# A change to a kernel

A Trainium2 kernel in raw Bass for eight cores. Each change is traced through the code before it is run; then its result is given, and at the end why.

## The inputs

From the reference program:

~~~python
kernel_name = 'mk_decoder_preln_d1_seqx_r4_3db0e2'
~~~

The reference program's inputs, by name, type and shape, before any split over the cores:

~~~text
x: float32 [8, 512, 512]
ctx_2048: float32 [8, 64, 512]
itok_BxS_0_1023: int32 [8, 512]
L0_attn_wq: float32 [512, 512]
L0_attn_wk: float32 [512, 256]
L0_attn_wv: float32 [512, 256]
L0_attn_wo: float32 [512, 512]
L0_xattn_W_kvc: float32 [512, 128]
L0_xattn_W_dq: float32 [512, 192]
L0_xattn_W_uq: float32 [192, 2048]
L0_xattn_W_qr: float32 [192, 1024]
L0_xattn_W_uk: float32 [128, 2048]
L0_xattn_W_kr: float32 [128, 64]
L0_xattn_W_uv: float32 [128, 2048]
L0_xattn_W_o: float32 [2048, 512]
L0_ffn_w_gate: float32 [2048, 512]
L0_ffn_w_up: float32 [2048, 512]
L0_ffn_w_down: float32 [512, 2048]
~~~

## The kernel

This version passes the check below. Parts that the changes do not touch are left out, as marked.

~~~python
from contextlib import ExitStack
import concourse.bass as bass
from concourse import mybir
P = 128
F32 = mybir.dt.float32
F32R = mybir.dt.float32r
BF16 = mybir.dt.bfloat16
F8 = mybir.dt.float8e4
I32 = mybir.dt.int32
ALU = mybir.AluOpType
ACT = mybir.ActivationFunctionType
AX = mybir.AxisListType
NCORES = 8
S, D = 512, 512
NT, KC = S // P, D // P
# ... lines 16 to 18 left out
LATENT = (slice(0, P), slice(P, QC))
F = 2048
FC, FG = F // P, F // 512
EPS = 1e-5
NEG = -1e30
MAGIC = 12582912.0
SELF_SCALE = float(HD) ** -0.5
X_SCALE = float(P + R) ** -0.5
C512 = float(D) ** -0.5
C2048 = float(F) ** -0.5
STACKED = 6 * 16
MAX_JOBS = [(4 * (n // 8) + 2 * (n % 2), n % 8 // 2, 2 + 2 * (n % 3)) for n in range(32)]
BESIDE = [("values", 0, 0), ("values", 0, 1), ("values", 1, 0), ("values", 1, 1),
          ("keys", 0, 0, 0), ("keys", 0, 0, 1), ("keys", 0, 1, 0), ("keys", 0, 1, 1),
          ("keys", 1, 0, 0), ("keys", 1, 0, 1), ("keys", 1, 1, 0), ("keys", 1, 1, 1),
          ("vT", 0, 0), ("vT", 0, 1), ("vT", 1, 0), ("vT", 1, 1),
          ("values", 2, 0), ("values", 2, 1), ("values", 3, 0), ("values", 3, 1),
          ("warm", 0), ("none",), ("outputs", 0), ("warm", 1), ("outputs", 1), ("warm", 0), ("warm", 0),
          ("outputs", 2), ("warm", 1), ("outputs", 3), ("warm", 0), ("warm", 0)]
OUTPUTS_AT = [2, 6, 10, 14]
SUMS_AT = [3, 7, 11]
SIGNS_AT = [23, 26, 29]
MAXIMA_AT = 2
WEIGHED = [6, 0, 6, 0]
TOTAL_BANK = [7, 0, 5]
FRONT_BANK = [7, 6, 0, 7]
GATE_BANK = [1, 3, 1, 3]
UP_BANK = [2, 4, 2, 4]
HIDDEN_BANK = [5, 6, 5, 6]
DOWN_T_BANK = [[0, 7], [1, 3], [2, 4], [5, 6]]
DOWN_BANK = [0, 7, 0, 7]
SEMAPHORES = """
x_in0 x_in1 x_in2 x_in3 in_ident in_ctx in_wk in_wq in_wv in_rope in_wuk in_wuqT0 in_wuqT1 in_wuv in_wox0 in_wox1 in_wox2 in_wox3
in_wox4 in_wox5 in_wox6 in_wox7
in_iota in_seg in_wo in_wdq in_wqr0 in_wqr1 in_rope_x in_had in_ffn0 in_ffn1 in_ffn2 in_ffn3 stack0a stack0b stack1a stack1b stack2a stack2b rows_in store
const_ones xq_hi xq_lo wq_hi wq_lo wq_lo2 kd_zero ident_b mv rstd xn xt_ps xt proj v_ps vw rope_m rope_c rope_h rope_l
kv_ps kv kr_ps kr kd kT_ps kT vT_ps vT ak_ps ak ak_twice vo_ps vo
signs magic wabs wtot_ps wtot scaled gated ternary downed
smax_ps smax nms nmt_ps nmt st_ps probs low_sum high_sum pv den at wo_ps x1
dq_ps qc qc_lo wqr_hi wqr_lo ak_hi ak_lo vp_hi vp_lo xr_ps xcs sc_ps masked centred xexp xden xprob pt_ps ptx ptx_lo xo_ps x2 maskt ks_ones
had_ps fsc gdiag fround fint fintT_ps fintT gate_ps up_ps sg silu hid
xt_lo had2_ps hcopy pair halves across f2sc f2round f2int
f2round_tail f2int_tail f2intT_ps f2intT f2intT_tail down_ps y dve_step pool_step
""".split()
def block_kernel(nc, x, seg, ctxT, wq, wk, wv, wo, wkvc, wdq, wuqT, wqr, wuk, wkr2, wkrs2, wuv, wox,
                 gateT, upT, downT, had, rope_self, rope_cross, krope, iota, ident, out):
    ctx = ExitStack()
    with ctx:
        base, end = 16512, 229344
        at_byte = [base]
        def room(size):
            start = at_byte[0]
            at_byte[0] += (size + 31) // 32 * 32
            assert at_byte[0] <= end, at_byte[0] - end
            return start
        def place(name, shape, dt, offset=None):
            size = {F32: 4, F32R: 4, I32: 4, BF16: 2, F8: 1}[dt]
# ... lines 76 to 79 left out
        wq_sb = place("wq_sb", [P, KC, D], F32, A_W)
        wk_sb = place("wk_sb", [P, KC, G * HD], F32, A_W + 8192)
        wv_sb = place("wv_sb", [P, KC, G * HD], F32, A_W + 12288)
        wo_sb = place("wo_sb", [P, KC, D], F32, A_W)
        wqr1 = place("wqr1", [P, H * R], F32, A_W + 12288)
        A_ROT = room(16384)
        rot = place("rot", [P, 4, S], F32, A_ROT)
        parts = place("parts", [P, 4, S], F32R, A_ROT + 8192)
        had_sb = place("had_sb", [P, KC, D], F32R, A_ROT)
        down_w = place("down_w", [P, FC, D], F8, A_ROT + 8192)
# ... lines 90 to 98 left out
        xcur = place("xcur", [P, NT, D], F32)
# ... lines 100 to 113 left out
        f2s = place("f2s", [P, NT, 8], F32)
# ... lines 115 to 120 left out
        A_Q, A_K, A_V, A_P, A_XT, A_XN = (room(n) for n in (32768, 16384, 4096, 16384, 8192, 4096))
# ... lines 122 to 142 left out
        wq_hi = place("wq_hi", [P, KC, D], F32R, A_ST + 16384)
        wq_lo = place("wq_lo", [P, KC, D], F32R, A_ST + 24576)
        aT = place("aT", [P, KC, S], F32, A_XT)
        xn = place("xn", [P, 2, D], F32, A_XN)
        rows = place("rows", [H, S], F32R, A_XN)
        rcp = place("rcp", [P, S], F32, A_XN + 2048)
        vp = place("vp", [P, HP, D], F32, A_VP)
# ... lines 150 to 156 left out
        wox_sb = [place(f"wox_sb{n}", [P, 2, D], F32, at) for n, at in enumerate(
# ... lines 158 to 174 left out
        vp_hi = place("vp_hi", [P, HP, D], F32R, A_P)
        vp_lo = place("vp_lo", [P, HP, D], F32R, A_VP)
        ropex_sb = place("ropex_sb", [P, 2, S], F32, A_K + 8192)
        xT3 = place("xT3", [P, KC, P], F32R, A_K + 12288)
        fv = place("fv", [P, D], F32, A_K + 14336)
        xT3_lo = place("xT3_lo", [P, KC, P], F32R, A_V)
        fq = place("fq", [P, D], BF16, A_V + 2048)
        gdiag = place("gdiag", [P, P], F32, A_V + 3072)
        gsc = place("gsc", [P, 2, P], F32, A_W + 8192)
        fqT = place("fqT", [P, 2, KC, P], BF16, A_W + 9216)
        sg = place("sg", [P, 2, 512], F32, A_Q + 8192)
        sgate = place("sgate", [P, 2, 512], F32, A_Q + 12288)
        hid = [place(f"hid{n}", [P, FC, P], F32, (A_P, A_K)[n]) for n in range(2)]
        hx = [place(f"hx{n}", [P, FC, P], F32, (A_P + 8192, A_Q + 16384)[n]) for n in range(2)]
        hy = [place(f"hy{n}", [P, FC, P], F32, (A_ST, A_XT)[n]) for n in range(2)]
        fv2 = place("fv2", [P, F], F32, A_Q)
        f2q = place("f2q", [P, 2, F], BF16, A_VP)
        f2qT = place("f2qT", [P, FC, P], BF16, A_Q + 28672)
        ps = ctx.enter_context(nc.psum_tensor("ps", [P, 8, 512], F32))
        sems = {n: ctx.enter_context(nc.semaphore(n)) for n in SEMAPHORES}
        ternary_w = (gate_w, up_w, down_w)
        block = ctx.enter_context(nc.Block())
        def integers_ready(t, half):
            if t < NT - 1 or half:
                return "f2int", 2 * t + half + 1 if t < NT - 1 else 2 * t + 1
            return "f2int_tail", 1
        def transposed_ready(t, half):
# ... lines 202 to 207 stand in the diff
        def _(sp):
            def load(name, *pairs):
                for dst, src in pairs:
                    sp.dma_start(dst, src).then_inc(sems[name], 16)
            def load_ffn(n, quarters=range(4)):
                w = (gateT, upT, downT)[n].rearrange("(c p) n -> p c n", p=P)
                to = wst[:, :].rearrange("p (c n) -> p c n", n=w.shape[2])
                for quarter in quarters:
                    if n == 1:
                        sp.wait_ge(sems["gated"], quarter + 1)
                    elif n == 2:
                        sp.wait_ge(sems["ternary"], quarter + 1)
                    c = slice(w.shape[1] // 4 * quarter, w.shape[1] // 4 * (quarter + 1))
                    load(f"in_ffn{quarter}", (to[:, c, :], w[:, c, :]))
            def load_wox(p):
                load(f"in_wox{p}", (wox_sb[p][:, :, :],
                                    wox[2 * P * p:2 * P * (p + 1), :].rearrange("(u p) n -> p u n", p=P)))
            def stack(j, half, done):
                dst = ks[:, 4 * half:4 * half + 4, :] if j == 0 else qs[:, G * (j - 1) + 4 * half:G * (j - 1) + 4 * half + 4, :]
                src = slice(64 * half, 64 * half + 64)
                kinds = (0, 0, 1) if j == 0 else (0, 1, 0)
                for kind in range(2):
                    sp.wait_ge(sems["rope_l" if kind else "rope_h"], 2 * j + 2)
                    for c in range(3):
                        if kinds[c] != kind:
                            continue
                        for odd in range(2):
                            r0 = 32 * c + 16 * odd
                            sp.dma_start(dst[r0:r0 + 16, :, :].bitcast(F32),
                                         parts_of[j][src, 2 * kind + odd, :].bitcast(F32)).then_inc(sems[done], 16)
            load("in_ident", (ident_f[:, :], ident))
            for t in range(NT):
                load(f"x_in{t}", (xcur[:, t, :], x[t * P:(t + 1) * P, :]))
# ... lines 241 to 262 left out
            sp.wait_ge(sems["kT_ps"], 2)
            load_wox(0)
            load_wox(1)
            sp.wait_ge(sems["vT_ps"], 2)
            load_wox(2)
            load_wox(3)
            sp.wait_ge(sems["ak_ps"], 4)
            load_ffn(0, (0,))
            sp.wait_ge(sems["rope_m"], 12)
            load_wox(4)
            sp.wait_ge(sems["v_ps"], NT)
            load_wox(5)
            load_ffn(0, (1,))
            sp.wait_ge(sems["stack2a"], STACKED)
            sp.wait_ge(sems["stack2b"], STACKED)
            load_ffn(0, (2,))
            load_wox(6)
            load_wox(7)
            load_ffn(0, (3,))
            load("in_wo", (wo_sb[:, :, :], wo.rearrange("(c p) n -> p c n", p=P)))
            sp.wait_ge(sems["vo_ps"], 5)
            sp.wait_ge(sems["ak"], 4)
            sp.dma_start(ak1[QC - P:P, :], ak1[0:QC - P, :]).then_inc(sems["ak_twice"], 16)
            load("in_wdq", (wdq_sb[:, :, :].rearrange("p c n -> p (c n)"), wdq))
            sp.wait_ge(sems["vo_ps"], HP)
            load("in_wqr0", (wqr0[:, :], wqr[0:P, :]))
            load_ffn(1, (0, 1, 2))
            sp.wait_ge(sems["pv"], 4 * KC)
            sp.wait_ge(sems["den"], KC)
            load("in_wqr1", (wqr1[:, :], wqr[P:2 * P, :]))
            load_ffn(1, (3,))
            sp.wait_ge(sems["st_ps"], 2 * H)
# ... lines 295 to 303 stand in the diff
            def take(*banks):
                need = {}
                for b in banks:
                    if b in reader:
                        name, k = reader[b]
                        need[name] = max(need.get(name, k), k)
                for name, k in need.items():
                    pe.wait_ge(sems[name], k)
            def transposes_of_xn(n, b):
                pe.wait_ge(sems["xn"], n + 1)
                take(b)
                for c in range(KC):
                    mm = pe.transpose(ps[:, b, c * P:(c + 1) * P], xn[:, n % 2, c * P:(c + 1) * P], ident_f[:, :])
                mm.then_inc(sems["xt_ps"], 1)
                reader[b] = ("xt", n + 1) if n < 8 else ("xt_lo", n - 7)
            def warm_up(count, b):
                take(b)
                for _ in range(count):
                    pe.matmul(ps[:, b, 0:P], ones[:, :], ones[:, :], start=True, stop=True)
            def project_keys(odd, half):
                pe.wait_ge(sems["xt"], 2 * half + 2)
                pe.wait_ge(sems["in_wk"], 16)
                q = slice(256 * half, 256 * half + 256)
# ... lines 327 to 329 left out
                if half:
                    mm.then_inc(sems["proj"], 1)
                    reader[2 + odd] = ("rope_m", 4)
            def project(j, odds=(0, 1)):
                pe.wait_ge(sems["xq_lo"], 2)
                pe.wait_ge(sems["wq_lo" if j == 1 else "wq_lo2"], 1)
                for odd in odds:
                    b = 2 + 2 * j + odd
                    take(b)
                    cols = slice((2 * j - 2 + odd) * P, (2 * j - 1 + odd) * P)
                    for c in range(KC):
                        mm = three_products(ps[:, b, :], wq_hi[:, c, cols], wq_lo[:, c, cols], xq_hi[:, c, :], xq_lo[:, c, :],
                                            c == 0, c == KC - 1)
                    mm.then_inc(sems["proj"], 1)
                    reader[b] = ("rope_m", 4 * j + 4)
            def latent_context():
# ... lines 346 to 349 left out
                reader[7] = ("kv", 1)
            def rotary_keys():
# ... lines 352 to 355 left out
                reader[1] = ("kr", 1)
            def by_heads(w, name, half, b, heads=range(8)):
                if 0 in heads:
                    pe.wait_ge(sems["in_wuk" if name == "kT" else "in_wuv"], 16)
                    take(b)
                for u in heads:
                    mm = pe.matmul(ps[:, b, u * LK:(u + 1) * LK], w[:, 8 * half + u, :], kvT[:, :], start=True, stop=True)
                if 7 in heads:
                    mm.then_inc(sems[name + "_ps"], 1)
                    reader[b] = (name, half + 1)
            def keys_of_latent_queries(half, m, heads):
                if heads == 0:
                    pe.wait_ge(sems[f"in_wuqT{half}"], 16)
                    pe.wait_ge(sems["kT"], half + 1)
                    take(m)
# ... lines 371 to 374 left out
                if heads:
                    mm.then_inc(sems["ak_ps"], 1)
                    reader[m] = ("ak", 2 * half + m + 1)
            def values_to_outputs(p, b):
# ... lines 379 to 381 left out
                take(b)
# ... lines 383 to 386 left out
                reader[b] = ("vo", p + 1)
            def sum_weights(n):
                pe.wait_ge(sems["wabs"], 4 * n + 4)
                b = TOTAL_BANK[n]
                take(b)
                pe.matmul(ps[:, b, 0:4], ones[:, :], wabs[:, n, :], start=True, stop=True).then_inc(sems["wtot_ps"], 1)
                reader[b] = ("wtot", n + 1)
            def values(t, chunks=range(KC)):
                b = t % 2
                if 0 in chunks:
                    pe.wait_ge(sems["in_wv"], 16)
                    take(b)
# ... lines 399 to 401 left out
                if KC - 1 in chunks:
                    mm.then_inc(sems["v_ps"], 1)
                    reader[b] = ("vw", t + 1)
            def scores_for_max(n):
                h, t, b0 = MAX_JOBS[n]
                take(b0, b0 + 1)
                for u in range(2):
                    mm = pe.matmul(ps[:, b0 + u, :], qs[0:96, h + u, t * P:(t + 1) * P], ks[0:96, h // 2, :],
                                   start=True, stop=True)
                    reader[b0 + u] = ("smax", n + 1)
                mm.then_inc(sems["smax_ps"], 1)
            def maxima_to_rows(hg):
                pe.wait_ge(sems["nms"], hg + 1)
                take(0)
# ... lines 416 to 418 left out
                reader[0] = ("nmt", hg + 1)
            def scores(j):
                pair, kt, b0 = 2 * (j // 8) + j % 2, j % 8 // 2, 2 + 2 * (j % 2)
                take(b0, b0 + 1)
                for u in range(2):
                    mm = pe.matmul(ps[:, b0 + u, :], ks[0:98, pair, kt * P:(kt + 1) * P], qs[0:98, 2 * pair + u, :],
                                   start=True, stop=True)
                    reader[b0 + u] = ("probs", j + 1)
                mm.then_inc(sems["st_ps"], 1)
            def weigh(c, kt):
                b = WEIGHED[c]
                if kt == 0:
                    take(b)
# ... lines 432 to 438 left out
                reader[b] = ("at", c + 1)
            def denominators(c, part=0, parts=1):
                b = WEIGHED[c] + 1
                if part == 0:
                    take(b)
                    pe.wait_ge(sems["low_sum"], 2 * c + (2 if parts == 1 else 1))
                    pe.wait_ge(sems["high_sum"], 2 * c + (2 if parts == 1 else 1))
                for strip in range(4):
                    cols = slice(512 * (strip % 2), 512 * (strip % 2) + 512)
                    p = pt[(8 * c + 2 * part + 2 + strip // 2) % 8][:, cols] if part else psum[:, strip // 2, cols]
                    mm = pe.matmul(ps[HD * strip:HD * (strip + 1), b, :], ones[:, 0:HD], p, start=part == 0,
                                   stop=part == parts - 1, tile_position=(0, HD * strip))
                if part == parts - 1:
                    mm.then_inc(sems["den"], 1)
                    reader[b] = ("at", c + 1)
            def project_out(t, chunks):
                take(t + 2)
# ... lines 456 to 458 left out
                if KC - 1 in chunks:
                    mm.then_inc(sems["wo_ps"], 1)
                    reader[t + 2] = ("x1", t + 1)
                else:
                    reader.pop(t + 2, None)
            def latent_queries(half):
                take(6, 7)
                for i in range(2):
                    t = 2 * half + i
                    pe.wait_ge(sems["xt"], 4 + t + 1)
                    for m in range(2):
# ... lines 470 to 472 left out
                        if i:
                            mm.then_inc(sems["dq_ps"], 1)
                            reader[6 + m] = ("qc_lo", 2 * half + m + 1)
# ... lines 476 to 479 left out
            def latent_products(to, pairs, stop=False):
                for n, (a, b) in enumerate(pairs):
                    mm = pe.matmul(to, a, b, start=n == 0, stop=stop and n == len(pairs) - 1)
                return mm
            def rope_queries(half):
# ... lines 485 to 487 left out
                for p in range(HP):
                    m = HP * half + p
                    b = m % 4
                    take(b)
                    q = slice(256 * half, 256 * half + 256)
                    cols = slice(p * P, (p + 1) * P)
                    mm = latent_products(ps[:, b, 0:256],
                                         ((wqr_hi[0][:, cols], qc[0][:, q]), (wqr_hi[0][:, cols], qc_lo[:, q]),
                                          (wqr_lo[0][:, cols], qc[0][:, q]), (wqr_hi[1][:, cols], qc[1][:, q]),
                                          (wqr_lo[1][:, cols], qc[1][:, q])), True)
                    mm.then_inc(sems["xr_ps"], 1)
                    reader[b] = ("xcs", m + 1)
            def cross_scores(t):
                pe.wait_ge(sems["ak_lo"], 2)
                q = slice(t * P, t * P + P)
                ql = slice((t % 2) * P, (t % 2) * P + P)
                for hb in range(2):
                    b = 4 + 2 * (t % 2) + hb
                    take(b)
                    cols = slice(512 * hb, 512 * hb + 512)
                    latent_products(ps[:, b, :],
                                    ((qc[0][:, q], ak_hi[0][:, cols]), (qc[0][:, q], ak_lo[0][:, cols]),
                                     (qc_lo[:, q], ak_hi[0][:, cols]), (qc[1][:, q], ak_hi[1][:, cols]),
                                     (qc[1][:, q], ak_lo[1][:, cols])))
# ... lines 512 to 517 left out
                    reader[b] = ("masked", t + 1)
                mm.then_inc(sems["sc_ps"], 1)
            def cross_transposes(t):
                pe.wait_ge(sems["xprob"], t + 1)
                for hb in range(2):
                    take(hb)
# ... lines 524 to 528 left out
                    reader[hb] = ("ptx_lo", 2 * t + hb + 1)
            def cross_out(t, pairs=range(HP)):
                b = 2 + t % 2
                if 0 in pairs:
                    take(b)
# ... lines 534 to 539 left out
                if HP - 1 in pairs:
                    mm.then_inc(sems["xo_ps"], 1)
                    reader[b] = ("x2", t + 1)
            def ffn_rotate(t):
                b = FRONT_BANK[t]
                take(b)
# ... lines 546 to 550 left out
                reader[b] = ("fround", t + 1)
            def ffn_integers(t):
                b = FRONT_BANK[t]
                take(b)
# ... lines 555 to 561 left out
                reader[b] = ("fintT", t + 1)
            def ffn_gate_up(t, groups):
                pe.wait_ge(sems["fintT"], t + 1)
                for g in groups:
                    for b, w, sem, user in ((GATE_BANK[g], gate_w, "gate_ps", "sg"), (UP_BANK[g], up_w, "up_ps", "hid")):
                        take(b)
# ... lines 568 to 573 left out
                        reader[b] = (user, FG * t + g + 1)
            def ffn_hidden_rotate(t, groups):
                for g in groups:
                    b = HIDDEN_BANK[g]
                    take(b)
                    pe.wait_ge(sems["hid"], FG * t + g + 1)
                    for u in range(4):
                        mm = pe.matmul(ps[:, b, u * P:(u + 1) * P], hid[t % 2][:, 4 * g + u, :],
                                       had_sb[:, 0, 0:P].bitcast(F32), start=True, stop=True)
                    mm.then_inc(sems["had2_ps"], 1)
                    reader[b] = ("pair" if g % 2 else "hcopy", 2 * t + g // 2 + 1)
            def ffn_down_transposes(t, halves):
                for half in halves:
                    b = DOWN_T_BANK[t][half]
                    take(b)
                    wait_for(pe, *integers_ready(t, half))
                    for c in range(8):
                        k = 8 * half + c
                        mm = pe.transpose(ps[:, b, :].bitcast(BF16)[:, c * P:(c + 1) * P],
                                          f2q[:, t % 2, k * P:(k + 1) * P], ident_b[:, :])
                    mm.then_inc(sems["f2intT_ps"], 1)
                    reader[b] = transposed_ready(t, half)
            def ffn_down(t):
# ... lines 597 to 608 stand in the diff
            pe.wait_ge(sems["in_ident"], 16)
            for t in range(NT):
                transposes_of_xn(t, t % 2)
                if t < 2:
                    warm_up(2, 7)
                if t == 2:
                    project_keys(0, 0)
            project_keys(1, 0)
            for odd in range(2):
                project_keys(odd, 1)
            project(1)
            latent_context()
            project(2, (0,))
            rotary_keys()
            project(2, (1,))
            for half in range(2):
                by_heads(wuk_sb, "kT", half, half)
            warm_up(10, 6)
            pe.wait_ge(sems["stack0a"], STACKED)
            pe.wait_ge(sems["stack1a"], STACKED)
            for n in range(32):
                if n == 8:
                    pe.wait_ge(sems["stack1b"], STACKED)
# ... lines 632 to 706 left out
            cross_out(2)
            pe.wait_ge(sems["in_had"], 16)
            ffn_rotate(0)
            transposes_of_xn(9, FRONT_BANK[1])
            cross_out(3, range(4))
            pe.wait_ge(sems["ident_b"], 1)
            ffn_integers(0)
            ffn_rotate(1)
            cross_out(3, range(4, HP))
            pe.wait_ge(sems["gated"], 4)
            pe.wait_ge(sems["ternary"], 4)
            for n in range(FG * NT + 2):
                t, g = divmod(n, FG)
                if t < NT:
                    ffn_gate_up(t, (g,))
                if n >= 2:
                    ffn_hidden_rotate((n - 2) // FG, ((n - 2) % FG,))
                if g == (2 if t else 1) and t + 1 < NT:
                    ffn_integers(t + 1)
                if g == 1 and t + 2 < NT:
                    transposes_of_xn(8 + t + 2, FRONT_BANK[t + 2])
                if g == 3 and t + 2 < NT:
# ... lines 729 to 735 stand in the diff
            warm_up(8, HIDDEN_BANK[2])
            ffn_down_transposes(2, (0, 1))
            ffn_down(2)
            ffn_down_transposes(3, (0, 1))
            ffn_down(3)
        @block.scalar
        def _(act):
            def copy_out(name, k, to, b, cols=512):
                act.wait_ge(sems[name + "_ps"], k)
                act.copy(to, ps[0:to.shape[0], b, 0:cols]).then_inc(sems[name], 1)
            def evacuate_xt(n, b, to):
                act.wait_ge(sems["xt_ps"], n + 1)
                act.copy(to, ps[:, b, :].rearrange("p (c q) -> p c q", c=KC)).then_inc(sems["xt"], 1)
            def high_parts(j):
                for odd in range(2):
                    act.wait_ge(sems["rope_c"], 2 * j + odd + 1)
                    act.copy(parts_of[j][:, odd, :], rot[:, 2 * odd, :]).then_inc(sems["rope_h"], 1)
            def signs(n, quarter):
                act.wait_ge(sems[f"in_ffn{quarter}"], 16 * (n + 1))
                cols = slice(F * quarter, F * (quarter + 1))
                w = ternary_w[n][:, :, :].rearrange("p c n -> p (c n)")[:, cols]
                act.activation(w, wst[:, cols], ACT.Sign, saturate=False).then_inc(sems["signs"], 1)
            def sums(n, quarter):
                act.wait_ge(sems["signs"], 4 * n + quarter - 3)
                cols = slice(F * quarter, F * (quarter + 1))
                act.activation(wst[:, cols], wst[:, cols], ACT.Abs, accum_out=wabs[:, n, quarter:quarter + 1]
                               ).then_inc(sems["wabs"], 1)
            def magnitudes(n, quarter):
                act.wait_ge(sems[f"in_ffn{quarter}"], 16 * (n + 1))
                cols = slice(F * quarter, F * (quarter + 1))
                w = ternary_w[n][:, :, :].rearrange("p c n -> p (c n)")[:, cols]
                act.activation(w, wst[:, cols], ACT.Abs, saturate=False, accum_out=wabs[:, n, quarter:quarter + 1]
                               ).then_inc(sems["wabs"], 1)
            def rounded_signs(n, quarter):
# ... lines 770 to 773 left out
                cols = slice(F * quarter, F * (quarter + 1))
                w = ternary_w[n][:, :, :].rearrange("p c n -> p (c n)")[:, cols]
                act.activation(w, wst[:, cols], ACT.Sign, bias=unmagic[:, :], saturate=False
# ... lines 777 to 820 left out
            def ffn_intT(t):
                act.wait_ge(sems["fintT_ps"], t + 1)
                if t > 1:
                    act.wait_ge(sems["sg"], FG * (t - 1))
                    act.wait_ge(sems["up_ps"], FG * (t - 1))
# ... lines 826 to 828 left out
            def ffn_silu(t, groups):
                for g in groups:
                    n = FG * t + g
# ... lines 832 to 835 left out
            def copy_pair(t, half):
                act.wait_ge(sems["had2_ps"], FG * t + 2 * half + 1)
# ... lines 838 to 841 left out
            def ffn_round2(t):
                act.wait_ge(sems["f2sc"], t + 1)
                for half in range(2) if t < NT - 1 else (1,):
                    cols = slice(1024 * half, 1024 * half + 1024)
                    act.activation(fv2[:, cols], hy[t % 2][:, 8 * half:8 * half + 8, :].rearrange("p u q -> p (u q)"),
                                   ACT.Copy, bias=MAGIC, scale=f2s[:, t, 2:3]).then_inc(sems["f2round"], 1)
            def ffn_integers2(t):
                for half in range(2) if t < NT - 1 else (1,):
                    cols = slice(1024 * half, 1024 * half + 1024)
# ... lines 851 to 853 left out
                    act.activation(f2q[:, t % 2, cols], fv2[:, cols], ACT.Copy, bias=-MAGIC).then_inc(sems["f2int"], 1)
            def ffn_int2T(t):
                for half in range(2) if t < NT - 1 else (1,):
                    act.wait_ge(sems["f2intT_ps"], 2 * t + half + 1)
                    if t:
                        act.wait_ge(sems["down_ps"], t)
                    act.copy(f2qT[:, 8 * half:8 * half + 8, :].rearrange("p c q -> p (c q)"),
# ... lines 861 to 863 left out
            for t in range(NT):
                q = slice(t * P, (t + 1) * P)
# ... lines 866 to 869 left out
            for half in range(2):
                cols = slice(256 * half, 256 * half + 256)
                act.copy(wq_hi[:, :, cols], wq_sb[:, :, cols]).then_inc(sems["wq_hi"], 1)
# ... lines 873 to 952 left out
            for n in range(FG * NT):
                t, g = divmod(n, FG)
# ... lines 955 to 987 left out
        def _(dve):
# ... lines 989 to 998 left out
            def ln_normalise(n, src):
# ... lines 1000 to 1002 left out
                dve.tensor_scalar(xn[:, n % 2, :], src, mv[:, n, 0:1], rstd[:, n:n + 1], ALU.subtract, ALU.mult
                                  ).then_inc(sems["xn"], 1)
            def context_keys():
                dve.wait_ge(sems["kr_ps"], 1)
                for n in range(2):
                    for v in range(2):
                        last = dve.tensor_tensor(ktmp[:, 2 * v + n, :], ps[:, 1, n * LK:(n + 1) * LK],
                                                 krope_sb[:, 2 * v + n, :], ALU.mult)
# ... lines 1011 to 1013 left out
                for v in range(2):
                    for u in range(2):
                        q = slice(64 * u, 64 * u + 64)
                        dve.tensor_tensor(kd[q, v, q], ktmp[q, 2 * v, :], ktmp[q, 2 * v + 1, :], ALU.add
                                          ).then_inc(sems["kd"], 1)
            def thresholds(n):
                dve.wait_ge(sems["wtot_ps"], n + 1)
                dve.tensor_reduce(wsum[:, n:n + 1], ps[:, TOTAL_BANK[n], 0:4], AX.X, ALU.add).then_inc(sems["wtot"], 1)
                dve.wait_ge(sems["wtot"], n + 1)
                step(dve.tensor_scalar(wsc[:, n:n + 1], wsum[:, n:n + 1], 1.0 / (F * D), EPS, ALU.mult, ALU.max))
                settle()
                if n == 1:
                    step(dve.tensor_scalar(wthr[:, n:n + 1], wsc[:, n:n + 1], 0.5, None, ALU.mult))
# ... lines 1027 to 1029 left out
            def ternary(n, quarter):
                cols = slice(F * quarter, F * (quarter + 1))
                w = ternary_w[n][:, :, :].rearrange("p c n -> p (c n)")[:, cols]
                dve.scalar_tensor_tensor(w, wst[:, cols], wthr[:, n:n + 1], w, ALU.is_gt, ALU.mult, saturate=False
                                         ).then_inc(sems["ternary"], 1)
            def scaled(n, quarter):
                cols = slice(F * quarter, F * (quarter + 1))
                dve.tensor_scalar(wst[:, cols], wst[:, cols], wthr[:, n:n + 1], MAGIC, ALU.mult, ALU.add
                                  ).then_inc(sems["scaled"], 1)
            def rotate(j):
                if j:
                    dve.wait_ge(sems["rope_l"], 2 * j)
                for v in (0, 2, 1, 3):
                    dve.wait_ge(sems["proj"], 2 * j + v % 2 + 1)
                    dve.tensor_tensor(rot[:, v, :], ps[:, 2 + 2 * j + v % 2, :], rope_sb[:, (v + v // 2) % 2, :],
                                      ALU.mult).then_inc(sems["rope_m"], 1)
            def combine(j):
                dve.wait_ge(sems["rope_m"], 4 * j + 4)
                dve.tensor_tensor(rot[:, 0, :], rot[:, 0, :], rot[:, 1, :], ALU.subtract).then_inc(sems["rope_c"], 1)
                dve.tensor_tensor(rot[:, 2, :], rot[:, 2, :], rot[:, 3, :], ALU.add).then_inc(sems["rope_c"], 1)
# ... lines 1050 to 1067 left out
            def sum_probabilities(n):
                first, second = (pt[(4 * n + m) % 8][:, :] for m in (1, 3))
                total = psum[:, 1, :]
                if n % 2:
                    dve.wait_ge(sems["probs"], 4 * n + 2)
                    dve.wait_ge(sems["high_sum"], n)
                    step(dve.tensor_tensor(total, total, first, ALU.add))
                    dve.wait_ge(sems["probs"], 4 * n + 4)
                    settle()
                    dve.tensor_tensor(total, total, second, ALU.add).then_inc(sems["high_sum"], 1)
# ... lines 1078 to 1083 left out
                dve.tensor_tensor(total, first, second, ALU.add).then_inc(sems["high_sum"], 1)
# ... lines 1085 to 1087 left out
            def normalise_heads(c):
# ... lines 1089 to 1095 left out
                dve.tensor_tensor(aT[:, c, :], ps[:, b, :], rcp[:, :], ALU.mult).then_inc(sems["at"], 1)
            def rotate_queries(half):
# ... lines 1098 to 1101 left out
                for p in range(HP):
                    m = HP * half + p
                    dve.wait_ge(sems["xr_ps"], m + 1)
                    q = slice(256 * half, 256 * half + 256)
                    dve.tensor_tensor(xc[:, p, :], ps[:, m % 4, 0:256], ropex_sb[:, 0, q], ALU.mult)
                    dve.tensor_tensor(xs[:, p, :], ps[:, m % 4, 0:256], ropex_sb[:, 1, q], ALU.mult
                                      ).then_inc(sems["xcs"], 1)
            def latent_low(half):
                for m in range(2):
                    dve.wait_ge(sems["qc"], 2 * half + m + 1)
                    q = slice(256 * half, 256 * half + 256)
                    part = slice(64 * m, P)
                    dve.tensor_tensor((qc[1] if m else qc_lo)[part, q], ps[part, 6 + m, 0:256], qc[m][part, q].bitcast(F32),
# ... lines 1115 to 1123 left out
            def mask_and_centre(t):
# ... lines 1125 to 1131 left out
                dve.tensor_tensor(e, ps[:, b0:b0 + 2, :].rearrange("p b (h k) -> p (b h) k", k=LK),
                                  maskt[:, t:t + 1, :].broadcast_to([P, H, LK]), ALU.add).then_inc(sems["masked"], 1)
# ... lines 1134 to 1138 left out
            def denominators(t):
                dve.wait_ge(sems["xexp"], t + 1)
                step(dve.tensor_reduce(xsum[:, t, :], ex[:, t % 2, :, :], AX.X, ALU.add))
                settle()
                dve.reciprocal(xrec[:, t, :], xsum[:, t, :]).then_inc(sems["xden"], 1)
            def residual2(t):
                dve.wait_ge(sems["xo_ps"], t + 1)
                dve.tensor_tensor(xcur[:, t, :], ps[:, 2 + t % 2, :], xcur[:, t, :], ALU.add).then_inc(sems["x2"], 1)
            def ffn_stats(t):
                dve.wait_ge(sems["x2"], t + 1)
                ln_stats(8 + t, xcur[:, t, :])
            def ffn_ln(t):
                ln_normalise(8 + t, xcur[:, t, :])
            def ffn_scales(t):
# ... lines 1153 to 1155 left out
                step(dve.tensor_scalar(fs[:, t, 1:2], fs[:, t, 0:1], C512, EPS, ALU.mult, ALU.max))
                settle()
                step(dve.reciprocal(fs[:, t, 4:5], fs[:, t, 1:2]))
                dve.tensor_scalar(fs[:, t, 5:6], fs[:, t, 1:2], wsc[:, 0:1], 1.0 / 127.0, ALU.mult, ALU.mult)
                step(dve.tensor_scalar(fs[:, t, 6:7], fs[:, t, 1:2], wsc[:, 1:2], C2048 / 127.0, ALU.mult, ALU.mult))
                settle()
                dve.tensor_scalar(fs[:, t, 2:3], fs[:, t, 4:5], 127.0 * C512, None, ALU.mult).then_inc(sems["fsc"], 1)
# ... lines 1163 to 1167 left out
            def scaled_gate(t, g):
                n = FG * t + g
# ... lines 1170 to 1172 left out
                dve.tensor_tensor(sg[:, n % 2, :].rearrange("p (u q) -> p u q", u=4),
                                  ps[:, GATE_BANK[g], :].rearrange("p (u q) -> p u q", u=4),
                                  gsc[:, t % 2:t % 2 + 1, :].broadcast_to([P, 4, P]), ALU.mult).then_inc(sems["sg"], 1)
            def hidden(t, g):
                n = FG * t + g
                dve.wait_ge(sems["silu"], n + 1)
                dve.wait_ge(sems["up_ps"], n + 1)
                if t > 1 and g == 0:
                    dve.wait_ge(sems["had2_ps"], FG * (t - 1))
                dve.tensor_tensor(hid[t % 2][:, 4 * g:4 * g + 4, :].rearrange("p u q -> p (u q)"), sgate[:, n % 2, :],
                                  ps[:, UP_BANK[g], :], ALU.mult).then_inc(sems["hid"], 1)
            def pair(t, half):
                dve.wait_ge(sems["hcopy"], 2 * t + half + 1)
                dve.wait_ge(sems["had2_ps"], FG * t + 2 * half + 2)
                a, b = (hx[t % 2][:, 8 * half + n:8 * half + n + 4, :].rearrange("p u q -> p (u q)") for n in (0, 4))
                bank = ps[:, HIDDEN_BANK[2 * half + 1], :]
                step(dve.tensor_tensor(b, a, bank, ALU.subtract))
                dve.tensor_tensor(a, a, bank, ALU.add).then_inc(sems["pair"], 1)
            def high_half(t):
                dve.wait_ge(sems["pair"], 2 * t + 2)
                dve.wait_ge(sems["f2round"], 2 * t - 2)
                for level in range(2):
                    settle()
                    src, dst = (hx[t % 2], hy[t % 2]) if level == 0 else (hy[t % 2], hx[t % 2])
                    a, b = (w[:, FC // 2:FC, :].rearrange("p (r u m) q -> p r u (m q)", u=2, m=1 << level)
                            for w in (src, dst))
                    step(dve.tensor_tensor(b[:, :, 0, :], a[:, :, 0, :], a[:, :, 1, :], ALU.add))
                    step(dve.tensor_tensor(b[:, :, 1, :], a[:, :, 0, :], a[:, :, 1, :], ALU.subtract))
            def sums_across(t):
# ... lines 1202 to 1204 left out
                step(dve.tensor_tensor(hy[t % 2][:, 0:8, :], a, b, ALU.add))
# ... lines 1206 to 1208 left out
            def ffn_maximum2(t, half):
# ... lines 1210 to 1212 left out
                step(dve.tensor_reduce(f2s[:, t, 6 * half:6 * half + 1],
                                       hy[t % 2][:, 8 * half:8 * half + 8, :].rearrange("p u q -> p (u q)"), AX.X, ALU.max,
                                       apply_absolute_value=True))
            def ffn_scales2(t):
                settle()
                step(dve.tensor_scalar(f2s[:, t, 7:8], f2s[:, t, 0:1], f2s[:, t, 6:7], fs[:, t, 6:7], ALU.max, ALU.mult))
                settle()
                step(dve.tensor_scalar(f2s[:, t, 1:2], f2s[:, t, 7:8], EPS, None, ALU.max))
                settle()
                step(dve.reciprocal(f2s[:, t, 4:5], f2s[:, t, 1:2]))
                step(dve.tensor_scalar(f2s[:, t, 5:6], f2s[:, t, 1:2], wsc[:, 2:3], 1.0 / 127.0, ALU.mult, ALU.mult))
                settle()
                dve.tensor_scalar(f2s[:, t, 2:3], f2s[:, t, 4:5], fs[:, t, 6:7], 127.0, ALU.mult, ALU.mult
                                  ).then_inc(sems["f2sc"], 1)
            def ffn_integers2(t):
                dve.wait_ge(sems["f2int"], 2 * t - 1)
                dve.wait_ge(sems["f2sc"], t + 1)
                dve.tensor_scalar(fv2[:, 0:1024], hy[t % 2][:, 0:8, :].rearrange("p u q -> p (u q)"), f2s[:, t, 2:3], MAGIC,
                                  ALU.mult, ALU.add).then_inc(sems["f2round_tail"], 1)
                dve.wait_ge(sems["f2round_tail"], 1)
                dve.wait_ge(sems["f2intT_ps"], 2 * t - 2)
                dve.tensor_scalar(f2q[:, t % 2, 0:1024], fv2[:, 0:1024], MAGIC, None, ALU.subtract
                                  ).then_inc(sems["f2int_tail"], 1)
            def ffn_int2T(t):
                dve.wait_ge(sems["f2intT_ps"], 2 * t + 1)
                dve.wait_ge(sems["down_ps"], t)
# ... lines 1239 to 1247 stand in the diff
                if t:
                    ln_normalise(t - 1, xcur[:, t - 1, :])
            ln_normalise(NT - 1, xcur[:, NT - 1, :])
            for half in range(2):
                q = slice(256 * half, 256 * half + 256)
                dve.wait_ge(sems["xq_hi"], 2 * half + 2)
                dve.tensor_tensor(xq_lo[:, :, q], xT[:, :, q], xq_hi[:, :, q].bitcast(F32), ALU.subtract
                                  ).then_inc(sems["xq_lo"], 1)
            dve.wait_ge(sems["wq_hi"], 1)
            dve.tensor_tensor(wq_lo[:, :, 0:256], wq_sb[:, :, 0:256], wq_hi[:, :, 0:256].bitcast(F32), ALU.subtract
                              ).then_inc(sems["wq_lo"], 1)
            dve.wait_ge(sems["in_rope"], 16)
            rotate(0)
            combine(0)
            low_parts(0)
            rotate(1)
            combine(1)
            low_parts(1)
            context_keys()
            rotate(2)
            combine(2)
            low_parts(2)
# ... lines 1270 to 1274 left out
                if n == 4:
                    thresholds(0)
                    scaled(0, 0)
                if n and n % 2 == 0:
                    normalise_heads(n // 2 - 1)
                sum_probabilities(n)
                if n < 4:
                    copy_outputs(4 + n)
                else:
                    scaled(0, n - 3)
            normalise_heads(KC - 1)
            for t in range(NT):
                dve.wait_ge(sems["wo_ps"], t + 1)
                dve.tensor_tensor(xcur[:, t, :], ps[:, t + 2, :], xcur[:, t, :], ALU.add).then_inc(sems["x1"], 1)
                dve.wait_ge(sems["x1"], t + 1)
                ln_stats(4 + t, xcur[:, t, :])
                if t:
                    ln_normalise(4 + t - 1, xcur[:, t - 1, :])
            ln_normalise(7, xcur[:, 3, :])
            latent_low(0)
            rotate_queries(0)
            latent_low(1)
            thresholds(1)
# ... lines 1298 to 1306 stand in the diff
            cross_low(0)
            mask_and_centre(2)
            cross_low(1)
            mask_and_centre(3)
            denominators(2)
            denominators(3)
            residual2(0)
            ffn_stats(0)
            cross_low(2)
            ffn_ln(0)
            residual2(1)
            ffn_stats(1)
            cross_low(3)
            ffn_ln(1)
            ffn_xt_low(0)
            thresholds(2)
            scaled(2, 0)
            scaled(2, 1)
            residual2(2)
            ffn_stats(2)
            ffn_scales(0)
            ffn_xt_low(1)
            ffn_ln(2)
# ... lines 1330 to 1334 left out
            for n in range(FG * NT):
                t, g = divmod(n, FG)
                scaled_gate(t, g)
                if n:
                    hidden((n - 1) // FG, (n - 1) % FG)
                if g == 0:
                    if t == 0:
                        ffn_ln(3)
                    elif t < NT - 1:
                        ffn_scales(t + 1)
                    if t >= 2:
                        ffn_maximum2(t - 2, 0)
                elif g == 1:
                    if t:
                        pair(t - 1, 1)
                    if t >= 2:
                        ffn_maximum2(t - 2, 1)
                        ffn_scales2(t - 2)
                elif g == 2:
                    if t + 2 < NT:
                        ffn_xt_low(t + 2)
                else:
                    if t:
                        sums_across(t - 1)
                        differences_across(t - 1)
# ... lines 1360 to 1369 stand in the diff
            ffn_maximum2(NT - 1, 0)
            ffn_maximum2(NT - 1, 1)
            ffn_scales2(NT - 1)
            ffn_integers2(NT - 1)
            ffn_out(1)
            ffn_int2T(NT - 1)
            ffn_out(2)
            ffn_out(3)
        @block.gpsimd
        def _(pool):
            steps = [0]
            def step(ins):
                steps[0] += 1
                ins.then_inc(sems["pool_step"], 1)
            def settle():
                pool.wait_ge(sems["pool_step"], steps[0])
            def rsqrt(n):
                pool.wait_ge(sems["mv"], n + 1)
                step(pool.tensor_scalar(vare[:, n:n + 1], mv[:, n, 1:2], EPS, None, ALU.add))
                settle()
                pool.tensor_tensor(rstd[:, n:n + 1], vare[:, n:n + 1], mhalf[:, :], ALU.pow).then_inc(sems["rstd"], 1)
            pool.memset(ones[:, :], 1.0).then_inc(sems["const_ones"], 1)
# ... lines 1392 to 1403 left out
            step(pool.tensor_scalar(seg_8[:, :], seg_f[:, :], -8.0, None, ALU.add))
            settle()
            for t in range(NT):
                pool.tensor_scalar(maskt[:, t, :], iota_sb[:, :], seg_f[:, t:t + 1], NEG, ALU.is_gt, ALU.mult)
                step(pool.tensor_scalar(mask_lo[:, :], iota_sb[:, :], seg_8[:, t:t + 1], NEG, ALU.is_lt, ALU.mult))
                settle()
                last = pool.tensor_tensor(maskt[:, t, :], maskt[:, t, :], mask_lo[:, :], ALU.add)
# ... lines 1411 to 1417 left out
            def sum_probabilities(n):
                first, second = (pt[(4 * n + m) % 8][:, :] for m in (0, 2))
                total = psum[:, 0, :]
                if n % 2:
                    pool.wait_ge(sems["probs"], 4 * n + 1)
                    pool.wait_ge(sems["low_sum"], n)
                    step(pool.tensor_tensor(total, total, first, ALU.add))
                    pool.wait_ge(sems["probs"], 4 * n + 3)
                    settle()
                    pool.tensor_tensor(total, total, second, ALU.add).then_inc(sems["low_sum"], 1)
# ... lines 1428 to 1433 left out
                pool.tensor_tensor(total, first, second, ALU.add).then_inc(sems["low_sum"], 1)
            def rows_of_maxima(hg):
                pool.wait_ge(sems["nmt"], hg + 1)
                for part in range(2):
                    pool.dma_start(qs[96 + part:97 + part, 8 * hg:8 * hg + 8, :].bitcast(F32),
                                   rows[8 * part:8 * part + 8, :].bitcast(F32)).then_inc(sems["rows_in"], 16)
# ... lines 1440 to 1461 left out
            def normalise(t):
                pool.wait_ge(sems["xden"], t + 1)
                e = ex[:, t % 2, :, :]
                pool.tensor_tensor(e, e, xrec[:, t, :].unsqueeze(2).broadcast_to([P, H, LK]), ALU.mult
# ... lines 1466 to 1471 left out
            def butterfly(t, half):
                pool.wait_ge(sems["pair"], 2 * t + half + 1)
# ... lines 1474 to 1477 left out
                for level in range(2):
# ... lines 1479 to 1481 left out
                    step(pool.tensor_tensor(b[:, :, 0, :], a[:, :, 0, :], a[:, :, 1, :], ALU.add))
# ... lines 1483 to 1492 left out
def _tables(np):
    f = np.float32
    had = np.array([[1.0]], f)
    while had.shape[0] < D:
# ... lines 1497 to 1509 left out
def kernel(x, ctx_2048, itok_BxS_0_1023, L0_attn_wq, L0_attn_wk, L0_attn_wv, L0_attn_wo, L0_xattn_W_kvc,
# ... lines 1511 to 1524 left out
    shared = dict(
        wq=a(L0_attn_wq).reshape(D, 2, 2, 4, HD // 2, 2).transpose(0, 1, 5, 2, 4, 3).reshape(D, D),
        wk=by_rows(a(L0_attn_wk).reshape(D, 2, 4, HD // 2, 2).transpose(0, 4, 1, 3, 2).reshape(D, G * HD)),
# ... lines 1528 to 1541 left out
    out = nc.dram_tensor("out_0", (S, D), F32, kind="ExternalOutput").ap()
# ... lines 1543 to 1545 left out
~~~

## The check

Each version is built for the chip and then run in the instruction-level simulator with its race detector on. The run must end, and the outputs must be finite and agree with the reference within bounds. A version can fail by a data race, a semaphore race, a deadlock, NaN or inf, wrong values, a read of memory that it has not written, or a refusal by the build. The simulator fills memory that was never written with NaN and refuses most reads of bytes that still belong to an earlier tile. The race detector takes semaphore waits and drains, with what follows from them, as order. Queue order serves between TensorE's matmuls and transposes, except in the row-tile case below; on another engine it does not order a compute instruction's write after an earlier compute instruction's read, whatever the distance. It also counts as data races, when nothing orders them, two engines on one PSUM bank and 32-partition quadrant, reads included; two matmuls from different row tiles of one tiling mode into one bank and quadrant; and two Pool instructions in which different Q7 cores both read or both write the same 16 partitions, the cores being counted from each operand's start partition. A wait on an engine's compute instruction covers its earlier compute instructions. Most reads of SBUF or PSUM bytes last written under another tensor's name are refused, padding included.

## Change 1, to the kernel above

~~~diff
--- before.py
+++ after.py
@@ -202,6 +202,8 @@
             if t < NT - 1 or half:
                 return "f2intT", 2 * t + half + 1 if t < NT - 1 else 2 * t + 1
             return "f2intT_tail", 1
+        def output_parts(t):
+            return (slice(0, D // 2), slice(D // 2, D)) if t == NT - 1 else (slice(0, D),)
         def wait_for(engine, name, count):
             engine.wait_ge(sems[name], count)
         @block.sync
@@ -295,9 +297,10 @@
             load("in_rope_x", (ropex_sb[:, :, :], rope_cross))
             load_ffn(2)
             for t in range(NT):
-                sp.wait_ge(sems["y"], t + 1)
-                sp.dma_start(out[t * P:(t + 1) * P, :], xcur[:, t, :]).then_inc(sems["store"], 16)
-            sp.wait_ge(sems["store"], 16 * NT)
+                for part, cols in enumerate(output_parts(t)):
+                    sp.wait_ge(sems["y"], t + part + 1)
+                    sp.dma_start(out[t * P:(t + 1) * P, cols], xcur[:, t, cols]).then_inc(sems["store"], 16)
+            sp.wait_ge(sems["store"], 16 * (NT + 1))
         @block.tensor
         def _(pe):
             reader = {}
@@ -597,12 +600,15 @@
                 if t == 0:
                     pe.wait_ge(sems["downed"], 4)
                 take(DOWN_BANK[t])
-                for half in range(2):
-                    wait_for(pe, *transposed_ready(t, half))
-                    for c in range(8):
-                        k = 8 * half + c
-                        mm = pe.matmul(ps[:, DOWN_BANK[t], :], f2qT[:, k, :], down_w[:, k, :], start=k == 0, stop=k == FC - 1)
-                mm.then_inc(sems["down_ps"], 1)
+                for cols in output_parts(t):
+                    for half in range(2):
+                        if cols.start == 0:
+                            wait_for(pe, *transposed_ready(t, half))
+                        for c in range(8):
+                            k = 8 * half + c
+                            mm = pe.matmul(ps[:, DOWN_BANK[t], cols], f2qT[:, k, :], down_w[:, k, cols], start=k == 0,
+                                           stop=k == FC - 1)
+                    mm.then_inc(sems["down_ps"], 1)
                 reader[DOWN_BANK[t]] = ("y", t + 1)
             pe.wait_ge(sems["const_ones"], 1)
             warm_up(12, 7)
@@ -729,7 +735,7 @@
                     ffn_rotate(t + 2)
                 if t == NT - 1 and g == 0:
                     ffn_down_transposes(0, (0, 1))
-                if t == NT - 1 and g == 2:
+                if n == FG * NT:
                     ffn_down(0)
             ffn_down_transposes(1, (0, 1))
             ffn_down(1)
@@ -1239,9 +1245,10 @@
                 dve.tensor_copy(f2qT[:, 0:8, :].rearrange("p c q -> p (c q)"), ps[:, DOWN_T_BANK[t][0], :].bitcast(BF16)
                                 ).then_inc(sems["f2intT_tail"], 1)
             def ffn_out(t):
-                dve.wait_ge(sems["down_ps"], t + 1)
-                dve.scalar_tensor_tensor(xcur[:, t, :], ps[:, DOWN_BANK[t], :], f2s[:, t, 5:6], xcur[:, t, :],
-                                         ALU.mult, ALU.add).then_inc(sems["y"], 1)
+                for part, cols in enumerate(output_parts(t)):
+                    dve.wait_ge(sems["down_ps"], t + part + 1)
+                    dve.scalar_tensor_tensor(xcur[:, t, cols], ps[:, DOWN_BANK[t], cols], f2s[:, t, 5:6], xcur[:, t, cols],
+                                             ALU.mult, ALU.add).then_inc(sems["y"], 1)
             for t in range(NT):
                 dve.wait_ge(sems[f"x_in{t}"], 16)
                 ln_stats(t, xcur[:, t, :])
@@ -1298,9 +1305,9 @@
             for quarter in range(2):
                 ternary(1, quarter)
             mask_and_centre(0)
-            ternary(1, 2)
             rotate_queries(1)
             denominators(0)
+            ternary(1, 2)
             mask_and_centre(1)
             denominators(1)
             ternary(1, 3)
@@ -1360,10 +1367,10 @@
                     pair(t, 0)
             hidden(NT - 1, FG - 1)
             ffn_maximum2(2, 0)
-            ffn_out(0)
-            pair(NT - 1, 1)
             ffn_maximum2(2, 1)
             ffn_scales2(2)
+            pair(NT - 1, 1)
+            ffn_out(0)
             high_half(NT - 1)
             sums_across(NT - 1)
             differences_across(NT - 1)
~~~

### Trace

1. The diff, hunk by hunk.
 - `output_parts(t)`: new helper. It gives one slice 0:512 for t=0..2, and 0:256 then 256:512 for t=3.
 - SP stores: tile 3 goes out in two DMAs. This touches `y`, `store`, `xcur` and `out`.
 - `ffn_down`: tile 3 runs as two column passes into bank `DOWN_BANK[3]` = 7. `down_ps` rises once per pass.
 - PE loop: `ffn_down(0)` moves from n=14 to n=16. This touches bank 0, `f2qT` and `down_ps`.
 - `ffn_out`: tile 3 is read in two parts from bank 7, with `y` and `down_ps` counts.
 - DVE: `ternary(1, 2)` moves after `rotate_queries(1)` and `denominators(0)`.
 - DVE tail: `ffn_maximum2(2, 1)` and `ffn_scales2(2)` move before `pair(NT - 1, 1)`, and `ffn_out(0)` moves after it.

2. Helper and counts. Do the semaphore totals still agree? `down_ps` becomes 1, 2, 3 after tiles 0 to 2, then 4 and 5 within tile 3. `ffn_out(3)` waits `t + part + 1` = 4, then 5. `y` becomes 1, 2, 3, 4, 5, and SP waits 1, 2, 3, 4, 5. There are five stores of 16, and the last wait is `16 * (NT + 1)` = 80. All the counts match and none is too high.

3. SP stores. Could the first store of tile 3 read columns still being written? It reads `xcur[:, 3, 0:256]` after y >= 4, which is part 0's increment. Part 1 writes columns 256:512, so the bytes are disjoint. The second store waits for 5. The two DRAM column ranges are disjoint too.

4. `ffn_down(3)` on PE, traced by hand. `take(7)`: `reader[7]` is ("y", 2), set by `ffn_down(1)`; tile 3's own transposes use `DOWN_T_BANK[3]` = [5, 6], so that entry stands.
 Pass one, cols 0:256: it waits for both halves of `transposed_ready(3, half)`, runs k=0..15 into `ps[:, 7, 0:256]`, and the k=15 matmul does `then_inc(sems["down_ps"], 1)`, giving 4.
 Pass two, cols 256:512: `cols.start` is 256, so no transposed wait runs; pass one already waited on the same data. There is no `take` between the passes, since `take(DOWN_BANK[t])` stands before the `for cols` loop. Sixteen matmuls write `ps[:, 7, 256:512]`, and the last one brings `down_ps` to 5.

5. Does the second pass's `start=k == 0` damage the first result? The Trainium skill's page on PSUM says that `first_mm` clears the bits of the whole bank over the written quadrants, not the data. Pass one is complete and nothing accumulates onto it again. Columns 0:256 keep their values, and pass two starts by overwriting. The arithmetic is sound.

6. What does DVE do meanwhile? `ffn_out(3)` part 0:
 `dve.wait_ge(sems["down_ps"], t + part + 1)` is a wait for 4, which pass one alone meets.
 It then issues `dve.scalar_tensor_tensor(xcur[:, t, cols], ps[:, DOWN_BANK[t], cols], ...)`, reading bank 7, columns 0:256, on all 128 partitions.
 PE is free at that moment to run k=0..15 of pass two, writing bank 7, columns 256:512, on all four quadrants. Is any edge present between them? PE waits on nothing after down_ps = 4: the transposed waits are skipped, and the reader entry ("y", 4) is set only after both passes and is not used again. DVE does not wait for 5 until after its first read. Nothing orders the pair in either direction.
 The columns are disjoint, but the rule is by bank and quadrant. The skill's PSUM page reports that a TensorE write and a VectorE read at disjoint columns of one bank × quadrant collide, and the check counts two engines there as a data race. This is a conflict on bank 7 that follows from the program itself, whatever the timing.

7. Could an earlier instruction of DVE delay part 0 until down_ps reaches 5? The order is `ffn_int2T(NT - 1)`, `ffn_out(2)`, `ffn_out(3)`. `ffn_int2T(3)` waits for down_ps 3, and `ffn_out(2)` for 3. None waits for 5, so the finding of step 6 stands.

8. `ffn_down(0)` at n=16. Can the later place make a cycle? The PE order is: n=16 `ffn_hidden_rotate(3, (2,))`, `ffn_down(0)`; n=17 `ffn_hidden_rotate(3, (3,))`; then the transposes of tile 1.
 `ffn_down(0)` needs `f2intT` for tile 0, whose transposes were issued at n=12. ACT's `ffn_int2T(1)` waits for f2intT_ps 3 and then down_ps 1. The transposes giving f2intT_ps 3 come after the whole loop, so down_ps 1 already precedes them in PE order. No new cycle follows from that wait. ACT's exact call order is left out.

9. DVE tail. `pair(3, 1)` needs hcopy 8 and had2_ps 16, from `ffn_hidden_rotate(3, (3,))` at n=17. That call takes bank 6 with reader ("pair", 7), given by `pair(3, 0)` at DVE's last g=3 trip, which precedes all of the tail. Does it need `ffn_out(0)`? No, it needs nothing of `y`. `ffn_down(2)` takes bank 0 with ("y", 1), now met after `pair(3, 1)`. `pair` waits on nothing that follows `ffn_down(2)`, so no cycle appears.
 `ffn_scales2(2)` opens with `settle()`, which covers the steps of both maxima. The moved `ffn_out(0)` reads `f2s[:, 0, 5:6]`, written by an older step that later settles cover. These moves are clean in the printed lines.

10. `ternary(1, 2)` now follows `denominators(0)`, which waits for xexp 1. The third quarter's signs come before the third `ternary` increment as before, and quarters 0, 1, 2, 3 keep their order, so SP's `ternary` counts 3 and 4 still name the right quarters. Could ACT wait for quarter 2's reload before the exponential of tile 0? Those ACT lines are left out and no cycle can be shown. The PE wait `sems["ternary"], 4` lies before the FFN loop, well after.

11. Operand legality: each column slice starts at 0 or 256. An fp32 output of 256 columns stays inside one bank, `down_w[:, k, cols]` is a plain slice, and DVE takes one PSUM tensor input. No new name or unwritten byte appears.

12. Weighing: counts, values and progress hold in what is printed. The certain fault is in tile 3. The first `ffn_out` read of bank 7 is released at down_ps = 4 while the second matmul pass writes the same bank and quadrants with no wait between. The hidden ACT order leaves a small chance of a hang. The forecast is a data race reported on PSUM bank 7 between TensorE and VectorE.

Verdict before the run: it fails with a data race (chance of passing: 3 in 100).

### Result

The version failed with a data race.

~~~text
PsumBankConflict: PSUM bank conflict (core 0): DVE READ(ps) and the earlier PE WRITE(ps) both use PSUM bank 7, partitions 0-31, and nothing orders them: the earlier instruction is PE instruction #1614 and engine DVE is only synchronized with PE instructions through #1598.
Prior Instruction I-2373 :  PE Matmult out=[dt.float32@ps_set+3840:[[4096, 128], [1, 256]]] in=[dt.float8e4@down_w_57_set+7936:[[8192, 128], [1, 256]], dt.bfloat16@f2qT_175_set+1920:[[2048, 128], [1, 128]]] start_tensor_calc=False stop_tensor_calc=True tile_size=(128, 128) tile_position=(0, 0)  update:S[down_ps]++1
Current Instruction I-3562 : DVE TensorScalarPtr wait:S[down_ps]>=4 out=[dt.float32@xcur_66_set+1536:[[2048, 128], [1, 256]]] in=[dt.float32@ps_set+3584:[[4096, 128], [1, 256]], dt.float32@f2s_81_set+29:[[32, 128], [1, 1]], dt.float32@xcur_66_set+1536:[[2048, 128], [1, 256]]] op0=AluOpType.mult reverse0=False op1=AluOpType.add reverse1=False apply_transpose=False is_tensor_scalar_addr=False is_scalar_tensor_tensor=True is_tensor_tensor_scan=False negate_second_output=False  update:S[y]++1
~~~

## Trying a fix

Step 6 found this fault. The message pairs `ffn_out(3)`'s read of bank 7 at 3584, released by `down_ps` >= 4, with the second pass's matmul #1614 at 3840; DVE is synchronized only through #1598. The second pass needs its own bank; waiting for 5 would undo the split.

~~~diff
--- before.py
+++ after.py
@@ -47,5 +47,5 @@
 HIDDEN_BANK = [5, 6, 5, 6]
 DOWN_T_BANK = [[0, 7], [1, 3], [2, 4], [5, 6]]
-DOWN_BANK = [0, 7, 0, 7]
+DOWN_BANK = [0, 7, 0, 7, 1]
 SEMAPHORES = """
 x_in0 x_in1 x_in2 x_in3 in_ident in_ctx in_wk in_wq in_wv in_rope in_wuk in_wuqT0 in_wuqT1 in_wuv in_wox0 in_wox1 in_wox2 in_wox3
@@ -600,6 +600,6 @@
                 if t == 0:
                     pe.wait_ge(sems["downed"], 4)
-                take(DOWN_BANK[t])
-                for cols in output_parts(t):
+                for part, cols in enumerate(output_parts(t)):
+                    take(DOWN_BANK[t + part])
                     for half in range(2):
                         if cols.start == 0:
@@ -607,8 +607,8 @@
                         for c in range(8):
                             k = 8 * half + c
-                            mm = pe.matmul(ps[:, DOWN_BANK[t], cols], f2qT[:, k, :], down_w[:, k, cols], start=k == 0,
+                            mm = pe.matmul(ps[:, DOWN_BANK[t + part], cols], f2qT[:, k, :], down_w[:, k, cols], start=k == 0,
                                            stop=k == FC - 1)
                     mm.then_inc(sems["down_ps"], 1)
-                reader[DOWN_BANK[t]] = ("y", t + 1)
+                    reader[DOWN_BANK[t + part]] = ("y", t + part + 1)
             pe.wait_ge(sems["const_ones"], 1)
             warm_up(12, 7)
@@ -1248,5 +1248,5 @@
                 for part, cols in enumerate(output_parts(t)):
                     dve.wait_ge(sems["down_ps"], t + part + 1)
-                    dve.scalar_tensor_tensor(xcur[:, t, cols], ps[:, DOWN_BANK[t], cols], f2s[:, t, 5:6], xcur[:, t, cols],
+                    dve.scalar_tensor_tensor(xcur[:, t, cols], ps[:, DOWN_BANK[t + part], cols], f2s[:, t, 5:6], xcur[:, t, cols],
                                              ALU.mult, ALU.add).then_inc(sems["y"], 1)
             for t in range(NT):
~~~

The second pass writes bank 1 while DVE reads bank 7, so the two engines no longer meet. Bank 1 last held tile 1's transposes; `take(1)` waits for `f2intT` >= 3, already reached. Tiles 0 to 2 keep their banks and every count stays the same. The failed run had already reached `ffn_out(3)`, so an earlier hang is unlikely. The remaining risk is a fault in the last read or stores that the first report hid. Chance of passing: 94 in 100.

The patched version passed the check.

The pass confirms that separate banks clear the report (not run on a chip). The patch cures the fault: DVE may still read part 0 while PE runs pass two. It gives up no part of the change and uses one more bank. "The second pass needs its own bank; waiting for 5 would undo the split" is too strong: a wait for 5 before the first read would also order the pair, two reads and two stores would remain, and what would be lost is the overlap of the first read and its store with pass two.

## Why change 1 failed

The rule that decides the case comes from the stated check and the Trainium skill's PSUM page: two engines on one bank and quadrant need an order, whatever the columns. Before the change, one `down_ps` increment followed all of tile 3's matmuls, and that protected the read. A chip would be exposed too (not run): the page reports `PSUM_COLLISION`, and mostly wrong data for colliding reads, for such overlaps.

The trace in hindsight. The forecast was right, with the right cause. Step 6 decided it, and step 7 rightly excluded an earlier wait of DVE that could have protected the read. Steps 8 and 10 rested partly on left-out ACT lines, and step 12 kept a small chance of a hang. The pass of the patched version, which keeps the moved `ffn_down(0)`, `ternary(1, 2)` and DVE tail, settles those doubts for the simulator only. The trace named no second fault, and none appeared.

To carry over. When one PSUM result is split into column parts with a completion increment each, check whether the reader of the first part can run while TensorE still writes the next part in the same bank and quadrant; disjoint columns do not separate them.
